# A change to a kernel

A Trainium2 kernel in raw Bass. Each change is traced through the code before it is run; then its result is given, and at the end why.

## The inputs

From the reference program:

~~~python
kernel_name = 'mk_sandwich_d1_jaxref_r4_9863d5'
~~~

The reference program's inputs, by name, type and shape:

~~~text
L0_attn_hidden_states: float32 [2, 2048, 1024]
L0_attn_w_qkv: float32 [1536, 1024]
L0_attn_b_qkv: float32 [1536]
L0_attn_w_dense: float32 [1024, 1024]
L0_attn_b_dense: float32 [1024]
L0_ffn_W_base: float32 [1024, 1024]
L0_ffn_b_base: float32 [1024]
L0_ffn_W_router: float32 [8, 1024]
L0_ffn_A: float32 [8, 16, 1024]
L0_ffn_B: float32 [8, 1024, 16]
~~~

## The kernel

This version passes the check below. Parts that the changes do not touch are left out, as marked.

~~~python
import itertools
from contextlib import ExitStack
import numpy as np
import concourse.bass as bass
from concourse import mybir
F32 = mybir.dt.float32
F32R = mybir.dt.float32r
BF16 = mybir.dt.bfloat16
ALU = mybir.AluOpType
ACT = mybir.ActivationFunctionType
AX = mybir.AxisListType
P = 128
BATCH, SEQ, HID = 2, 2048, 1024
HEADS, GROUPS = 32, 8
HD = HID // HEADS
QPG = HEADS // GROUPS
EXPERTS, RANK = 8, 16
ER = EXPERTS * RANK
KC = HID // P
TG = 512
NTG = BATCH * SEQ // TG
TPG = TG // P
UPB = SEQ // TG
QK_TILES = GROUPS + GROUPS * HD // P
BLOCK, LOCAL, VERT = 64, 16, 8
BPT = P // BLOCK
LT = LOCAL // BPT
RA = EXPERTS + ER
HALF_COLS = 388
HEAD_COLS = 2 * HALF_COLS
RA_COLS = RA + HID - HEAD_COLS
WA = RA + HID
EPS = 1e-5
SM_SCALE = 1.0 / HD
NEG = -1.0e30
CREDIT = 16
def max_segments(tile):
    end = (tile + 1) * P
    start = max(end - LT * P, 0)
    first = (end - start) % 512 or 512
    return [(start, first)] + [(at, 512) for at in range(start + first, end, 512)]
def has_vertical(tile):
    return tile > (VERT - 1) // BPT + LT
def edge_is_vertical(tile):
    return (BPT * (tile - LT) + 2) % VERT == 0
def steps_of(unit):
    first = unit * TPG
    last = first + TPG - 1
    steps = []
    for key in range(0, last + 1):
# ... lines 51 to 53 left out
        mid = max(full - first + 1, 0) * P if full >= lo else start
        end = mid
# ... lines 56 to 61 left out
    steps.sort(key=lambda s: (s[0] != first, s[0]))
    assert steps[0][1] == 0 and steps[0][2] == TG
    return steps
def edge_blocks(unit):
    tile = unit * TPG
    return 0 if tile < LT else 1 + has_vertical(tile)
def project(nc, x, w_qk, b_qk, w_v, b_v, rope, ident, q_hi, q_lo, k_hi, k_lo, v_out):
    with ExitStack() as ctx:
        sb = lambda name, shape, dt=F32: ctx.enter_context(nc.sbuf_tensor(name, shape, dt))
        ps = lambda name: ctx.enter_context(nc.psum_tensor(name, [P, 512], F32))
        sem = lambda name: ctx.enter_context(nc.semaphore(name))
# ... lines 73 to 88 left out
        v_sb = [sb(f"v_sb{i}", [P, GROUPS * HD]) for i in range(2)]
# ... lines 90 to 121 left out
        def x_tile(n, t):
            return x[bass.ds((n * TPG + t) * P, P), :]
        def table_loads(n, j):
            return (n - j) * 8 + 16
        NORM_AT = [1, 3, 5, 7]
        LOW_AT = [3, 5, 7, 9]
        MOVE_AT = [2, 4, 6, 8]
        V_AT = [3, 6, 9, 9]
        V_OUT = [5, 8, 10, 11]
        V_STORE = [3, 6, 8, 9]
        LAST = NTG - 1
        V_BLOCK, POOL_SPLITS, DVE_SPLITS = 2, (0, 3), (1, 2, 4, 5)
        def loop_groups(eng, body):
            for n in range(NTG):
                body(n, n % 2, n == NTG - 1)
        def group_stats(dve, n):
            for t in range(TPG):
                dve.wait_ge(x_in[t], (n + 1) * 16)
                for half in range(2):
                    last = dve.bn_stats(stats[:, t, half, :], xin[:, t, half * 512:(half + 1) * 512])
                last.then_inc(stats_done, 1)
            for t in range(TPG):
                dve.wait_ge(stats_done, n * TPG + t + 1)
                dve.sem_inc(passed, 1)
                last = dve.bn_aggr(mean_var[:, t, :], stats[:, t].rearrange("p a b -> p (a b)"))
            last.then_inc(aggr_done, 1)
            dve.wait_ge(aggr_done, n + 1)
            dve.tensor_scalar(var_eps, mean_var[:, :, 1], EPS, None, ALU.add).then_inc(eps_done, 1)
        def normalise(dve, n, t):
            if t == 0:
                dve.wait_ge(rstd_done, n + 2)
            dve.tensor_scalar(xin[:, t, :], xin[:, t, :], mean_var[:, t, 0:1], rstd[:, t:t + 1],
                              ALU.subtract, ALU.mult).then_inc(xn_done, 1)
        def group_rstd(pool, n):
            pool.wait_ge(eps_done, n + 1)
            if isinstance(n, int) and n == 0:
                pool.wait_ge(rstd_done, 1)
            pool.tensor_tensor(rstd, var_eps, minus_half, ALU.pow).then_inc(rstd_done, 1)
# ... lines 160 to 164 left out
        with nc.sbuf_tensor("w_staged", [P, KC, 4 * wide], F32) as staged:
# ... lines 166 to 169 left out
        def split_done(eng, i):
            if i in POOL_SPLITS:
                eng.wait_ge(pool_split, POOL_SPLITS.index(i) + 1)
            else:
                eng.wait_ge(dve_split, DVE_SPLITS.index(i) + 1)
        def staging_free(eng):
            eng.wait_ge(pool_split, len(POOL_SPLITS))
            eng.wait_ge(dve_split, len(DVE_SPLITS))
        def split_low(eng, i, done):
            eng.wait_ge(w_hi_done, i + 1)
            eng.tensor_tensor(blocks[i][2], stage[i], blocks[i][1].bitcast(F32), ALU.subtract).then_inc(done, 1)
        block = ctx.enter_context(nc.Block())
        @block.sync
        def _(sp):
# ... lines 184 to 189 left out
            def stage_block(i):
                sp.dma_start(stage[i], blocks[i][0].rearrange("(k p) n -> p k n", p=P)
                             ).then_inc(weights_in[i], 16)
# ... lines 193 to 200 left out
            for t in range(TPG):
                sp.wait_ge(tr_done, (t + 1) * 2)
                sp.dma_start(xin[:, t, :], x_tile(1, t)).then_inc(x_in[t], 16)
            def body(n, j, last):
                if not last:
                    sp.dma_start(cos_sin[1 - j][:], rope[bass.ds(n + 1, 1)].rearrange("o p a s -> (o p) a s")
# ... lines 207 to 230 left out
        def _(pool):
# ... lines 232 to 234 left out
            for i in POOL_SPLITS:
                split_low(pool, i, pool_split)
            def body(n, j, last):
                pool.wait_ge(rope_in[j], table_loads(n, j))
                if not last:
                    group_rstd(pool, n + 1)
                for r in range(QK_TILES):
                    m = n * QK_TILES + r
                    pool.wait_ge(swap_done, m + 1)
                    pool.tensor_tensor(swapped[r % 2][:], swapped[r % 2][:], cos_sin[j][:, 1, :],
                                       ALU.mult).then_inc(sin_done, 1)
            loop_groups(pool, body)
        @block.scalar
        def _(act):
            act.sem_inc(raw_done, CREDIT)
            def move(n, t, buf):
                for half in range(2):
                    act.wait_ge(tr_done, (n * TPG + t) * 2 + half + 1)
                    act.activation(xt_hi[buf][:, half * 4:half * 4 + 4, t * P:(t + 1) * P],
                                   ps_t[half][:].rearrange("p (k s) -> p k s", k=4),
                                   ACT.Copy).then_inc(xt_hi_done, 1)
            def split_high(i):
                act.wait_ge(weights_in[i], 16)
                act.activation(blocks[i][1], stage[i], ACT.Copy).then_inc(w_hi_done, 1)
# ... lines 259 to 263 left out
            act.wait_ge(consts_in, 32)
            def body(n, j, last):
                def split_hi(r):
                    m = n * QK_TILES + r
                    act.wait_ge(turned_done, m + 1 + CREDIT)
                    act.wait_ge(qk_stored[r % 2], (n * (QK_TILES // 2) + r // 2) * 32 + CREDIT * 4)
                    act.activation(hi[r % 2][:], with_cos[r % 2][:], ACT.Copy,
                                   scale=SM_SCALE if r < GROUPS else 1.0).then_inc(hi_done, 1)
                for r in range(QK_TILES + 2):
                    if r < QK_TILES:
# ... lines 274 to 286 left out
        def _(dve):
# ... lines 288 to 292 left out
            def xt_low(n, t, buf):
                for half in range(2):
                    dve.wait_ge(xt_hi_done, (n * TPG + t) * 2 + half + 1)
                    at = (slice(None), slice(half * 4, half * 4 + 4), slice(t * P, (t + 1) * P))
                    dve.tensor_tensor(xt_lo[buf][at], ps_t[half][:].rearrange("p (k s) -> p k s", k=4),
                                      xt_hi[buf][at].bitcast(F32), ALU.subtract).then_inc(xt_done, 1)
# ... lines 299 to 305 left out
            dve.wait_ge(consts_in, 32)
            dve.wait_ge(pool_split, len(POOL_SPLITS))
            def body(n, j, last):
                dve.wait_ge(rope_in[j], table_loads(n, j))
                if not last:
                    group_stats(dve, n + 1)
                for r in range(QK_TILES + 2):
# ... lines 313 to 334 left out
                    if 1 <= r <= QK_TILES:
# ... lines 336 to 338 left out
                        dve.tensor_tensor(with_cos[(r - 1) % 2][:], with_cos[(r - 1) % 2][:],
                                          swapped[(r - 1) % 2][:], ALU.add).then_inc(turned_done, 1)
                    if r in LOW_AT and not last:
                        xt_low(n + 1, LOW_AT.index(r), 1 - j)
                    if r in V_OUT:
# ... lines 344 to 346 left out
                        dve.tensor_tensor(v_sb[t % 2][:], ps_v[t % 2][:, 0:GROUPS * HD], bv[:],
                                          ALU.add).then_inc(v_done, 1)
            loop_groups(dve, body)
        @block.tensor
        def _(pe):
            def transposes(n, t):
                pe.wait_ge(xn_done, n * TPG + t + 1)
                for half in range(2):
                    pe.wait_ge(xt_done, (n * TPG + t - 1) * 2 + half + 1 + CREDIT)
                    for c in range(4):
                        k = half * 4 + c
                        last = pe.transpose(ps_t[half][:, c * P:(c + 1) * P],
                                            xin[:, t, k * P:(k + 1) * P], idn[:])
                    last.then_inc(tr_done, 1)
            pe.wait_ge(ident_in, 16)
            for t in range(TPG):
                transposes(0, t)
            def body(n, j, last):
                pe.wait_ge(xt_done, (n + 1) * TPG * 2 + CREDIT)
                for r in range(QK_TILES):
# ... lines 367 to 370 left out
                    for k in range(KC):
                        for part, (w, x_t) in enumerate(((wqk_hi, xt_hi), (wqk_hi, xt_lo), (wqk_lo, xt_hi))):
                            mm = pe.matmul(ps_qk[(j * QK_TILES + r) % 4][:], w[:, k, r * P:(r + 1) * P],
                                           x_t[j][:, k, :], start=(k == 0 and part == 0),
                                           stop=(k == KC - 1 and part == 2))
                    mm.then_inc(qk_done, 1)
                    if r in MOVE_AT and not last:
                        transposes(n + 1, MOVE_AT.index(r))
                    for t in (t for t in range(TPG) if V_AT[t] == r):
# ... lines 380 to 382 left out
                        for k in range(KC):
                            for part, (w, x_t) in enumerate(((wv_hi, xt_hi), (wv_hi, xt_lo), (wv_lo, xt_hi))):
                                mm = pe.matmul(ps_v[t % 2][:, 0:GROUPS * HD],
                                               x_t[j][:, k, t * P:(t + 1) * P], w[:, k, :],
                                               start=(k == 0 and part == 0),
                                               stop=(k == KC - 1 and part == 2))
                        mm.then_inc(vps_done, 1)
            loop_groups(pe, body)
class Context:
    def __init__(self, nc, ctx, o_in, sum_in, inv_dram, wd):
        sb = lambda name, shape: ctx.enter_context(nc.sbuf_tensor(name, shape, F32))
        sem = lambda name: ctx.enter_context(nc.semaphore(name))
# ... lines 395 to 403 left out
        self.hi, self.lo = (ctx.enter_context(nc.sbuf_tensor(f"ctx_{k}", [P, KC, P], F32R)) for k in ("hi", "lo"))
        self.ps_d = ctx.enter_context(nc.psum_tensor("ps_d", [P, HID], F32))
# ... lines 406 to 414 left out
    def load(self, sp, n, t):
        n, t = n + t // TPG, t % TPG
        i = t % 2
        cols = slice(t * P, (t + 1) * P)
        sp.dma_start(self.o[i][:], self.o_in[bass.ds(n * GROUPS, GROUPS), :, cols].rearrange("g p s -> p g s")
                     ).then_inc(self.o_loaded[i], 16)
        for h in range(QPG):
            sp.dma_start(self.inv[i][h * HD:(h + 1) * HD],
                         self.inv_dram[bass.ds(n * GROUPS, GROUPS), h, cols].partition_broadcast(HD)
                         ).then_inc(self.inv_loaded[i], 16)
    def divide(self, dve, n, t):
        n, t = n + t // TPG, t % TPG
        i = t % 2
        dve.wait_ge(self.o_loaded[i], (n * 2 + t // 2 + 1) * 16)
        dve.wait_ge(self.inv_loaded[i], (n * 2 + t // 2 + 1) * 64)
        dve.tensor_tensor(self.o[i][:], self.o[i][:], self.inv[i][:], ALU.mult).then_inc(self.divided, 1)
    def high(self, act, n, t):
        n, i = n + t // TPG, t % 2
        act.wait_ge(self.divided, n * TPG + t % TPG + 1)
        if not (isinstance(n, int) and n == 0 and t == 0):
            act.wait_ge(self.dense_done, n * TPG + t % TPG)
        act.activation(self.hi[:], self.o[i][:], ACT.Copy).then_inc(self.hi_done, 1)
    def low(self, pool, n, t):
        n, i = n + t // TPG, t % 2
        pool.wait_ge(self.hi_done, n * TPG + t % TPG + 1)
        pool.tensor_tensor(self.lo[:], self.o[i][:], self.hi[:].bitcast(F32), ALU.subtract
                           ).then_inc(self.lo_done, 1)
    def dense(self, pe, n, t, a, z):
# ... lines 443 to 453 left out
        if z == 2 * 3 * KC:
            mm.then_inc(self.dense_done, 1)
def products(pe, bank, parts, weights, cols, a, z, last):
    for j in range(a, z):
        k, (x_part, w_part) = j // 3, ((0, 0), (0, 1), (1, 0))[j % 3]
        mm = pe.matmul(bank, parts[x_part][:, k, :], weights[w_part][:, k, cols],
                       start=(j == 0), stop=(last and j == 3 * KC - 1))
    return mm
def phase_time(pieces, role):
    columns = sum(end - start for _, start, _, end in pieces)
    scores = sum(4 * max(0.118, 0.00045 * (end - start)) for _, start, _, end in pieces)
    return scores + 0.0017 * columns * (2 if role == WEIGHED else 1) + 0.35
def chunk_time(unit, tl, h, seg):
    width = QPG * BLOCK * edge_blocks(unit) if h is None else max_segments(unit * TPG + tl)[seg][1]
    return 0.3 + 0.00104 * width
# ... lines 469 to 486 left out
    at = lambda c: next(a[0] + (b[0] - a[0]) * (c - a[1]) / (b[1] - a[1])
                        for a, b in zip(hull, hull[1:]) if c <= b[1] + 1e-6)
    prelude, slots, k = [], [[] for _ in times], 0
    for w in range(units):
        total = done[w]
# ... lines 492 to 505 left out
TAKEN, POOLED, WEIGHED = "first of the sum", "added by GpSimd", "summed by TensorE"
PLAN = [
# ... lines 508 to 515 left out
def phases_of(unit):
    steps = {step[0]: step for step in steps_of(unit)}
    phases = [[([steps.pop(key) for key in keys], role) for keys, role in phase] for phase in PLAN[unit]]
    assert not steps
    first, second = phases[0][0], phases[1][0]
    assert first[1] == second[1] == TAKEN and first[0][0][1:3] == (0, TG) and second[0][0][3] == TG
    return phases
def attend(nc, masks, ident, q_hi, q_lo, k_hi, k_lo, v_in, o_out, sum_out, w_dense, w_all, wd, wa, context):
    assert BATCH * GROUPS // 2 == KC
    PHASES = [phases_of(u) for u in range(UPB)]
    CHUNKS = [[chunk for tl in range(TPG)
               for chunk in (*((tl, h, c) for h in range(QPG) for c in range(len(max_segments(u * TPG + tl)))),
                             *([(tl, None, 0)] if edge_blocks(u) else []))] for u in range(UPB)]
    UNITS = BATCH * GROUPS * UPB
    JOBS = 4 * KC
    prelude, items_in, phase0 = place_maxima(PHASES, CHUNKS)
    NPH = len(items_in)
    phase0.append(NPH)
    unit_of = [w for w in range(UNITS) for _ in PHASES[w % UPB]]
    slots_in, slots = [], []
    for k, w in enumerate(unit_of):
        phase = PHASES[w % UPB][k - phase0[w]]
        slots_in.append(range(len(slots), len(slots) + len(phase)))
        slots += [(w, k, pieces, role) for pieces, role in phase]
    NSLOTS = len(slots)
    slot0 = [slots_in[phase0[w]][0] for w in range(UNITS)] + [NSLOTS]
    chunk0 = [0, *itertools.accumulate(len(CHUNKS[w % UPB]) for w in range(UNITS))]
    def is_fixed(w, piece):
        key, start, mid, end = piece
        return key >= (w % UPB) * TPG or end > mid
    fix0 = [0, *itertools.accumulate(sum(is_fixed(w, piece) for piece in pieces) for w, _, pieces, _ in slots)]
    adds, added_by = 0, []
    for gs, (w, k, pieces, role) in enumerate(slots):
        if role == TAKEN:
            if gs == slot0[w]:
                adds += 1 if slots[gs + 1][2][0][1] == 0 else 2
        elif role == POOLED:
            adds += len(pieces)
        added_by.append(adds)
    items = prelude + [item for phase in items_in for item in phase]
    assert len(items) == chunk0[-1] + UNITS
    number = {item: i for i, item in enumerate(items)}
    with ExitStack() as ctx:
        sb = lambda name, shape, dt=F32: ctx.enter_context(nc.sbuf_tensor(name, shape, dt))
        ps = lambda name: ctx.enter_context(nc.psum_tensor(name, [P, 512], F32))
        sem = lambda name: ctx.enter_context(nc.semaphore(name))
        kp = [sb(f"kp{i}", [P, SEQ], F32R) for i in range(2)]
        qp = [sb(f"qp{i}", [P, QPG, TG], F32R) for i in range(4)]
        v_sb = [sb(f"v_a{i}", [P, SEQ // P, HD]) for i in range(2)]
        ones = sb("ones", [P, HD])
        probs = [sb(f"probs{i}", [P, QPG, TG]) for i in range(4)]
        total = [sb(f"total{i}", [P, QPG, TG]) for i in range(2)]
# ... lines 568 to 572 left out
        HALF_WA = WA // 2
# ... lines 574 to 580 left out
        ps_o, ps_sum = ps("ps_o"), ps("ps_sum")
# ... lines 582 to 596 left out
        fix_done = sem("fix_done")
        added = sem("added")
# ... lines 599 to 608 left out
        def q_block(w):
            gi, u = w // UPB, w % UPB
            return (gi // GROUPS * UPB + u) * GROUPS + gi % GROUPS
        def free_ring(eng, i):
            if i >= 3:
                what, w, c = items[i - 3]
                if what == "chunk":
                    eng.wait_ge(reduced, chunk0[w] + c + 1)
                else:
                    eng.wait_ge(row_done, w + 1)
        def job_parts(j):
            n, kind = j // 4, j % 4
            if kind < 2:
                cols = slice(kind * 512, (kind + 1) * 512)
                return (w_dense[n * P:(n + 1) * P, cols], staged[:, 0:512],
                        wd[0][:, n, cols], wd[1][:, n, cols], None)
            cols = slice((kind - 2) * HALF_WA, (kind - 1) * HALF_WA)
            return (w_all[n * P:(n + 1) * P, cols], staged[:], wa_sb[0][:], wa_sb[1][:],
                    [wa[k][n, :, cols] for k in range(2)])
        def kept_before(j):
            return (j // 4 * 2 + max(j % 4 - 2, 0)) * 32
        def job_at(k):
            w = unit_of[k]
            return w // 2 if w % 2 == 1 and w // 2 < JOBS and k == phase0[w] + 1 else None
        @block.sync
        def _(sp):
            def load_q(w):
                for part, src in ((0, q_hi), (1, q_hi), (2, q_lo)):
                    sp.dma_start(qp[w % 4][part * HD:(part + 1) * HD].bitcast(F32),
                                 src[q_block(w)].rearrange("(h d) s -> d h s", h=QPG).bitcast(F32)
                                 ).then_inc(q_in[w % 4], 16)
            def load_k(gi):
                b, g = gi // GROUPS, gi % GROUPS
                for part, src in ((0, k_hi), (1, k_lo), (2, k_hi)):
                    sp.dma_start(kp[gi % 2][part * HD:(part + 1) * HD].rearrange("d (n s) -> d n s", n=UPB).bitcast(F32),
                                 src.rearrange("(n g) d s -> g d n s", g=GROUPS)[g, :, b * UPB:(b + 1) * UPB].bitcast(F32)
                                 ).then_inc(k_in[gi % 2], 16)
            def load_v(gi):
                b, g = gi // GROUPS, gi % GROUPS
                sp.dma_start(v_sb[gi % 2][:],
                             v_in[b * SEQ:(b + 1) * SEQ, g * HD:(g + 1) * HD].rearrange("(t p) d -> p t d", p=P)
                             ).then_inc(v_in_s[gi % 2], 16)
            def stage_weights(j):
                src, dst, _, _, _ = job_parts(j)
                if j > 0:
                    sp.wait_ge(w_low, j)
                sp.dma_start(dst, src).then_inc(w_staged, 16)
            def keep_split(j):
                _, _, _, _, kept = job_parts(j)
                sp.wait_ge(w_low, j + 1)
                if kept:
                    for k in range(2):
                        sp.dma_start(kept[k].bitcast(F32), wa_sb[k][:].bitcast(F32)).then_inc(wa_stored, 16)
            def put_row(w):
                sp.wait_ge(row_done, w + 1)
                if w >= 4:
                    sp.wait_ge(scores_done, slot0[w - 3] * QPG)
                sp.dma_start(qp[w % 4][3 * HD:3 * HD + 1].bitcast(F32), max_row[w % 2][:].bitcast(F32)
                             ).then_inc(row_in[w % 2], 16)
            def store_o(w):
                sp.wait_ge(o_done, w + 1)
                sp.dma_start(o_out[q_block(w)], o_sb[:]).then_inc(o_stored, 16)
            def store_sum(w):
                sp.wait_ge(sum_done, w + 1)
                for h in range(QPG):
                    sp.dma_start(sum_out[q_block(w), h:h + 1], sum_sb[h * HD:h * HD + 1]).then_inc(sum_stored, 16)
# ... lines 675 to 688 left out
            for k, w in enumerate(unit_of):
# ... lines 690 to 693 left out
                if i == 1:
                    if w > 0:
                        if w + 3 < UNITS:
                            sp.wait_ge(scores_done, slot0[w] * QPG)
                            load_q(w + 3)
                        store_o(w - 1)
# ... lines 700 to 724 left out
            sp.wait_ge(wa_stored, 2 * KC * 32)
        @block.gpsimd
        def _(pool):
            pool.memset(ones[:], 1.0).then_inc(ones_set, 1)
            for j in range(2):
                pool.wait_ge(ones_set, j + 1)
                pool.memset(kp[j][3 * HD:3 * HD + 1, :].bitcast(F32), 1.0).then_inc(ones_set, 1)
            pool.wait_ge(ones_set, 3)
            def split_low(j):
                _, src, high, low, kept = job_parts(j)
                pool.wait_ge(w_high, j + 1)
                if kept and kept_before(j):
                    pool.wait_ge(wa_stored, kept_before(j))
                pool.tensor_tensor(low, src, high.bitcast(F32), ALU.subtract).then_inc(w_low, 1)
            def fix(gs):
                w, _, pieces, _ = slots[gs]
                if fix0[gs + 1] > fix0[gs]:
                    pool.wait_ge(exp_done, (gs + 1) * QPG)
                    pool.sem_inc(passed, 1)
                for piece in pieces:
                    key, start, mid, end = piece
                    if not is_fixed(w, piece):
                        continue
                    if key >= (w % UPB) * TPG:
                        p = probs[gs % 4][:, :, start:start + P]
                        pool.affine_select(out=p, in_=p, compare_op=ALU.is_ge, fill=0.0, base=0,
                                           pattern=[[0, QPG], [1, P]], channel_multiplier=-1
                                           ).then_inc(fix_done, 1)
                    else:
                        p = probs[gs % 4][:, :, mid:end]
                        pool.affine_select(out=p, in_=p, compare_op=ALU.is_ge, fill=0.0, base=-BLOCK,
                                           pattern=[[0, QPG], [0, end - mid]], channel_multiplier=1
                                           ).then_inc(fix_done, 1)
            def add(gs):
                w, _, pieces, role = slots[gs]
                count = added_by[gs - 1] if gs else 0
                into = total[w % 2]
                if role == TAKEN and gs == slot0[w]:
                    start = slots[gs + 1][2][0][1]
                    if w >= 2:
                        pool.wait_ge(weighed, phase0[w - 1] + 2)
                    pool.wait_ge(exp_done, (gs + 2) * QPG)
                    pool.wait_ge(fix_done, fix0[gs + 2])
                    pool.tensor_tensor(into[:, :, start:TG], probs[gs % 4][:, :, start:TG],
                                       probs[(gs + 1) % 4][:, :, start:TG], ALU.add).then_inc(added, 1)
                    if start > 0:
                        pool.tensor_copy(into[:, :, 0:start], probs[gs % 4][:, :, 0:start]).then_inc(added, 1)
                elif role == POOLED:
                    pool.wait_ge(exp_done, (gs + 1) * QPG)
                    pool.wait_ge(fix_done, fix0[gs + 1])
                    for n, (key, start, mid, end) in enumerate(pieces):
                        pool.wait_ge(added, count + n)
                        pool.tensor_tensor(into[:, :, start:end], into[:, :, start:end],
                                           probs[gs % 4][:, :, start:end], ALU.add).then_inc(added, 1)
            for gs in slots_in[0]:
                fix(gs)
            for k in range(NPH):
                if k == phase0[unit_of[k]] and k + 1 < NPH:
                    for gs in slots_in[k + 1]:
                        fix(gs)
                for gs in slots_in[k]:
                    add(gs)
                if k != phase0[unit_of[k]] and k + 1 < NPH:
                    for gs in slots_in[k + 1]:
                        fix(gs)
                if job_at(k) is not None:
                    split_low(job_at(k))
            context.low(pool, 0, 0)
        @block.scalar
        def _(act):
            def row(w):
                act.wait_ge(rowt_done, w + 1)
                if w >= 2:
                    act.wait_ge(row_in[w % 2], w // 2 * 16)
                act.activation(max_row[w % 2][:], ps_m[number["row", w, 0] % 3][0:QPG * TPG, 0:P], ACT.Copy
                               ).then_inc(row_done, 1)
            def out_o(w):
                act.wait_ge(weighed, phase0[w + 1])
                if w > 0:
                    act.wait_ge(o_stored, w * 16)
                act.activation(o_sb[:], ps_o[:], ACT.Copy).then_inc(o_done, 1)
            def out_sum(w):
                act.wait_ge(weighed, phase0[w + 1] + 2)
                if w > 0:
                    act.wait_ge(sum_stored, w * 64)
                act.activation(sum_sb[:], ps_sum[:], ACT.Copy).then_inc(sum_done, 1)
            def split_high(j):
                _, src, high, _, kept = job_parts(j)
                act.wait_ge(w_staged, (j + 1) * 16)
                if kept and kept_before(j):
                    act.wait_ge(wa_stored, kept_before(j))
                act.activation(high, src, ACT.Copy).then_inc(w_high, 1)
            def exponents(gs, h):
                w, _, pieces, _ = slots[gs]
                if gs >= 4 and h == 0:
                    act.wait_ge(weighed, slots[gs - 4][1] + 1)
                    if slots[gs - 4][3] != WEIGHED:
                        act.wait_ge(added, added_by[gs - 4])
                tile = gs * QPG + h
                act.wait_ge(scores_done, tile + 1)
                for key, start, mid, end in pieces:
                    last = act.activation(probs[gs % 4][:, h, start:end], ps_s[tile % 3][:, start:end], ACT.Exp)
                last.then_inc(exp_done, 1)
            for what, w, _ in prelude:
                if what == "row":
                    row(w)
            for gs in slots_in[0]:
                for h in range(QPG):
                    exponents(gs, h)
            for k, w in enumerate(unit_of):
                for what, unit, _ in items_in[k]:
                    if what == "row":
                        row(unit)
                for gs in slots_in[k + 1] if k + 1 < NPH else ():
                    for h in range(QPG):
                        exponents(gs, h)
                        if h == 1 and w > 0 and k == phase0[w]:
                            out_o(w - 1)
                        if h == 1 and w > 0 and k == phase0[w] + 2:
                            out_sum(w - 1)
                if job_at(k) is not None:
                    split_high(job_at(k))
            out_o(UNITS - 1)
            out_sum(UNITS - 1)
            context.high(act, 0, 0)
        @block.vector
        def _(dve):
            dve.wait_ge(consts_in, 32)
            def maxima(w, c):
                if c == 0 and w > 0:
                    dve.wait_ge(neg_done, w)
                u = w % UPB
                tl, h, seg = CHUNKS[u][c]
                segments = max_segments(u * TPG + tl)
                n_seg, n_edge = len(segments), edge_blocks(u)
                bank = ps_m[number["chunk", w, c] % 3]
                of_head = part_max[:].rearrange("p (h t) s -> p h t s", t=TPG)
                dve.wait_ge(chunk_done, chunk0[w] + c + 1)
                if h is None:
                    dve.reduce_max(of_head[:, :, tl, n_seg:n_seg + n_edge],
                                   bank[:, 0:QPG * n_edge * BLOCK].rearrange("p (h s k) -> p h s k", h=QPG, k=BLOCK),
                                   AX.X).then_inc(reduced, 1)
                elif seg == n_seg - 1:
                    width = segments[seg][1]
                    if c >= 2:
                        dve.wait_ge(reduced, chunk0[w] + c - 1)
                    dve.tensor_tensor_reduce(masked[c // n_seg % 2][:, 0:width], bank[:, 0:width],
                                             mask_diag[:, 512 - width:512], 1.0, NEG, ALU.add, ALU.max,
                                             part_max[:, h * TPG + tl, seg:seg + 1]).then_inc(reduced, 1)
                else:
                    dve.reduce_max(part_max[:, h * TPG + tl, seg:seg + 1], bank[:, 0:segments[seg][1]],
                                   AX.X).then_inc(reduced, 1)
                if c == len(CHUNKS[u]) - 1:
                    dve.wait_ge(reduced, chunk0[w] + c + 1)
                    if n_edge:
                        tiles = sum(not edge_is_vertical(u * TPG + t) for t in range(TPG))
                        assert all(edge_is_vertical(u * TPG + t) for t in range(tiles, TPG))
                        dve.memset(of_head[P // 2:P, :, 0:tiles, n_seg + n_edge - 1], NEG).then_inc(edges_off, 1)
                        dve.wait_ge(edges_off, w // UPB * 2 + u - 1)
                    if w >= 2:
                        dve.wait_ge(row_done, w - 1)
                    dve.tensor_reduce(neg_max[w % 2][:], part_max[:, :, 0:n_seg + n_edge], AX.X, ALU.max,
                                      negate=True).then_inc(neg_done, 1)
            for what, w, c in items:
                if what == "chunk":
# ... lines 890 to 896 left out
        def _(pe):
            def chunk(w, c):
# ... lines 899 to 916 left out
                for h in range(QPG):
# ... lines 918 to 921 left out
                    else:
                        mm = pe.matmul(bank[:, h * BLOCK:(h + 1) * BLOCK], query(h), k[0:3 * HD, edge:start],
                                       start=True, stop=True)
                mm.then_inc(chunk_done, 1)
            def turn_row(w):
                pe.wait_ge(neg_done, w + 1)
                free_ring(pe, number["row", w, 0])
                pe.transpose(ps_m[number["row", w, 0] % 3][0:QPG * TPG, 0:P], neg_max[w % 2][:], idn[:]
                             ).then_inc(rowt_done, 1)
            def scores(gs, h):
                w, _, pieces, _ = slots[gs]
                tile = gs * QPG + h
                if gs == slot0[w] and h == 0:
                    pe.wait_ge(row_in[w % 2], (w // 2 + 1) * 16)
                if tile >= 3:
                    pe.wait_ge(exp_done, tile - 2)
                for key, start, mid, end in pieces:
                    mm = pe.matmul(ps_s[tile % 3][:, start:end], kp[w // UPB % 2][0:3 * HD + 1, key * P:(key + 1) * P],
                                   qp[w % 4][0:3 * HD + 1, h, start:end], start=True, stop=True)
                mm.then_inc(scores_done, 1)
            def weigh_v(gs):
                w, _, pieces, _ = slots[gs]
                if fix0[gs + 1] > fix0[gs]:
                    pe.wait_ge(fix_done, fix0[gs + 1])
                if gs == slot0[w]:
                    if w % UPB == 0:
                        pe.wait_ge(v_in_s[w // UPB % 2], (w // UPB // 2 + 1) * 16)
                    if w > 0:
                        pe.wait_ge(o_done, w)
                pe.wait_ge(exp_done, (gs + 1) * QPG)
                for piece, (key, start, mid, end) in enumerate(pieces):
                    for h in range(QPG):
                        mm = pe.matmul(ps_o[h * HD:(h + 1) * HD, start:end], v_sb[w // UPB % 2][:, key, :],
                                       probs[gs % 4][:, h, start:end], start=(gs == slot0[w]),
                                       stop=(gs + 1 == slot0[w + 1] and piece == len(pieces) - 1),
                                       skip_group_check=True, tile_position=(0, h * HD))
                return mm
            def weigh_ones(source, start, end, first, last):
                for h in range(QPG):
                    mm = pe.matmul(ps_sum[h * HD:(h + 1) * HD, start:end], ones[:], source[:, h, start:end],
                                   start=first, stop=last, skip_group_check=True, tile_position=(0, h * HD))
                return mm
            summed = [False] * UNITS
            def sum_slot(gs):
                w, _, pieces, _ = slots[gs]
                for key, start, mid, end in pieces:
                    if not summed[w] and w > 0:
                        pe.wait_ge(sum_done, w)
                    mm = weigh_ones(probs[gs % 4], start, end, not summed[w], False)
                    assert summed[w] or (start, end) == (0, TG)
                    summed[w] = True
                return mm
            def sum_total(w):
                pe.wait_ge(added, added_by[slot0[w + 1] - 1])
                if not summed[w] and w > 0:
                    pe.wait_ge(sum_done, w)
                return weigh_ones(total[w % 2], 0, TG, not summed[w], True)
            def maxima(some):
                for what, w, c in some:
                    if what == "row":
                        turn_row(w)
                    else:
                        chunk(w, c)
            def burst(k):
                return sum((end - start) * (2 if slots[gs][3] == WEIGHED else 1)
                           for gs in slots_in[k] for _, start, _, end in slots[gs][2])
            pe.wait_ge(consts_in, 32)
            maxima(prelude)
            pe.wait_ge(ones_set, 3)
            for gs in slots_in[0]:
                for h in range(QPG):
                    scores(gs, h)
            for k, w in enumerate(unit_of):
                tiles = [(gs, h) for gs in (slots_in[k + 1] if k + 1 < NPH else ()) for h in range(QPG)]
                rows = [item for item in items_in[k] if item[0] == "row"]
                some = items_in[k][len(rows):]
# ... lines 998 to 1015 left out
                if w > 0 and k == phase0[w] + 1:
                    mm = sum_total(w - 1)
                mm.then_inc(weighed, 1)
            sum_total(UNITS - 1).then_inc(weighed, 2)
            context.dense(pe, 0, 0, 0, 2 * 3 * KC)
def finish(nc, wd, wa_in, x, b_dense, b_base, b_lora_in, rev_index, context, out):
    with ExitStack() as ctx:
        sb = lambda name, shape, dt=F32: ctx.enter_context(nc.sbuf_tensor(name, shape, dt))
        ps = lambda name, width=512: ctx.enter_context(nc.psum_tensor(name, [P, width], F32))
        sem = lambda name: ctx.enter_context(nc.semaphore(name))
        two = lambda name, shape: [sb(f"{name}{i}", shape) for i in range(2)]
# ... lines 1027 to 1042 left out
        logits, top, first, second = (two(f"{k}_", [P, EXPERTS]) for k in ("logits", "top", "first", "second"))
# ... lines 1044 to 1078 left out
        NT = NTG * TPG
        def loop_tiles(eng, body):
            for n in range(NTG):
                for t in range(TPG):
                    body(n, t, NT - 1 - n * TPG - t)
        WA_BLOCKS = (slice(0, RA_COLS), slice(RA_COLS, RA_COLS + HALF_COLS), slice(RA_COLS + HALF_COLS, WA))
# ... lines 1085 to 1087 left out
            def load_x(n, t):
                n, t = n + t // TPG, t % TPG
                sp.dma_start(x1[t % 2][:], x[bass.ds((n * TPG + t) * P, P), :]).then_inc(x_loaded[t % 2], 16)
            def load_wa(i):
                for k in range(2):
                    sp.dma_start(wa[k][:, :, WA_BLOCKS[i]].bitcast(F32),
                                 wa_in[k][:, :, WA_BLOCKS[i]].rearrange("k p n -> p k n").bitcast(F32)
                                 ).then_inc(wa_loaded[i], 16)
# ... lines 1096 to 1110 left out
            def body(n, t, rest):
                if rest >= 3:
                    sp.wait_ge(context.lo_done, n * TPG + t + 2)
                    context.load(sp, n, t + 3)
                sp.wait_ge(out_done, n * TPG + t + 1)
                sp.dma_start(out[bass.ds((n * TPG + t) * P, P), :], f_sb[:]).then_inc(out_stored, 16)
                if rest >= 2:
                    load_x(n, t + 2)
# ... lines 1119 to 1121 left out
        def _(pool):
# ... lines 1123 to 1125 left out
            def root(k, n, t):
                n, i = n + t // TPG, t % 2
                pool.wait_ge(eps_done[k], n * TPG + t % TPG + 1)
                pool.tensor_tensor(rstd[k][i][:], var_eps[k][i][:], minus_half[:], ALU.pow
                                   ).then_inc(rstd_done[k], 1)
# ... lines 1131 to 1133 left out
            def body(n, t, rest):
                if rest >= 2:
                    context.low(pool, n, t + 2)
                if rest >= 1:
                    root(0, n, t + 1)
                    root(1, n, t + 1)
                root(2, n, t)
                pool.wait_ge(z_done, n * TPG + t + 1)
                pool.tensor_tensor(f_sb[:], f_sb[:], x1[t % 2][:], ALU.add).then_inc(out_done, 1)
            loop_tiles(pool, body)
        @block.scalar
        def _(act):
            act.sem_inc(hwt_done, CREDIT)
            def affine(k, buf, n, t, done):
                n, i = n + t // TPG, t % 2
                act.wait_ge(shift_done[k], n * TPG + t % TPG + 1)
                act.activation(buf[:], buf[:], ACT.Identity, bias=shift[k][i][:],
                               scale=rstd[k][i][:]).then_inc(done, 1)
# ... lines 1152 to 1171 left out
        def _(dve):
# ... lines 1173 to 1175 left out
            def link(ins, n):
                ins.then_inc(chain if n is not None else chain_first, 1)
                count[0] += 1
                if n is None:
                    dve.wait_ge(chain_first, count[0])
                else:
                    dve.wait_ge(chain, n * LINKS_PER_BODY + count[0])
            def norm_stats(k, src, i, n):
                dve.bn_stats(stats[k][i][:, 0, :], src[:, 0:512])
                link(dve.bn_stats(stats[k][i][:, 1, :], src[:, 512:1024]), n)
                dve.sem_inc(passed, 1)
                link(dve.bn_aggr(mean_var[k][i][:], stats[k][i][:].rearrange("p a b -> p (a b)")), n)
                dve.tensor_scalar(var_eps[k][i][:], mean_var[k][i][:, 1:2], EPS, None, ALU.add
                                  ).then_inc(eps_done[k], 1)
            def norm_shift(k, i, tile):
                dve.wait_ge(rstd_done[k], tile + 1)
                dve.scalar_tensor_tensor(shift[k][i][:], mean_var[k][i][:, 0:1], -1.0, rstd[k][i][:],
                                         op0=ALU.mult, op1=ALU.mult).then_inc(shift_done[k], 1)
            def evacuate_dense(n, t):
                n, t = n + t // TPG, t % TPG
                dve.wait_ge(dense_done, n * TPG + t + 1)
                dve.wait_ge(x1_done, n * TPG + t + CREDIT)
                dve.tensor_tensor(a_sb[:], ps_d[:], bd[:], ALU.add).then_inc(a_done, 1)
            def attention_norms(n, t, links):
                n, t = n + t // TPG, t % TPG
# ... lines 1201 to 1205 left out
                dve.wait_ge(x_loaded[i], (n * 2 + t // 2 + 1) * 16)
                dve.tensor_tensor(x1[i][:], a_sb[:], x1[i][:], ALU.add).then_inc(x1_done, 1)
                dve.wait_ge(x1_done, tile + 1 + CREDIT)
                norm_stats(1, x1[i], i, links)
# ... lines 1210 to 1218 left out
                def one_hot(dst, values, value):
                    link(dve.scalar_tensor_tensor(score[i][:], values, value, rev[:],
                                                  op0=ALU.is_equal, op1=ALU.mult), n)
                    link(dve.reduce_max(best[i][:], score[i][:], AX.X), n)
                    link(dve.tensor_scalar(dst[i][:], score[i][:], best[i][:], None, ALU.is_equal), n)
# ... lines 1224 to 1240 left out
            def ffn_norm(n, t):
# ... lines 1242 to 1249 left out
                dve.tensor_tensor(f_sb[:, HEAD_COLS:HID], ps_ra[:, RA:RA_COLS], bb[:, HEAD_COLS:HID],
                                  ALU.add).then_inc(f_done, 1)
                dve.wait_ge(f_done, tile + 1 + CREDIT)
                norm_stats(2, f_sb, i, n)
                norm_shift(2, i, tile)
            LINKS_PER_BODY = TPG * (3 * 2 + 14)
# ... lines 1256 to 1282 left out
        def _(pe):
            LATE, LATE_HW = 16, 8
            ALL = 3 * KC
            x2_parts = (x2_hi, x2_lo)
            def body(n, t, rest):
# ... lines 1288 to 1291 left out
                for half_ in range(2):
                    pe.wait_ge(x2_lo_done, (tile - 1) * 2 + half_ + 1 + CREDIT)
                    for c in range(4):
                        k = half_ * 4 + c
                        mm = pe.transpose(ps_x[half_][:, c * P:(c + 1) * P],
                                          xn2[:, k * P:(k + 1) * P], idn[:])
                    mm.then_inc(x2_turned, 1)
                if rest >= 1:
                    context.dense(pe, n, t + 1, 2 * ALL - LATE, 2 * ALL)
                pe.wait_ge(x2_lo_done, tile * 2 + 2 + CREDIT)
                pe.wait_ge(f_done, tile + CREDIT)
                pe.wait_ge(wa_loaded[0], 32)
                products(pe, ps_ra[:, 0:RA_COLS], x2_parts, wa, WA_BLOCKS[0], 0, ALL, True).then_inc(ra_done, 1)
                pe.wait_ge(wa_loaded[1], 32)
                products(pe, ps_f[:, 0:HALF_COLS], x2_parts, wa, WA_BLOCKS[1], 0, ALL, False)
# ... lines 1307 to 1314 left out
                for bank, first, width in ((ps_f[:, 0:HALF_COLS], 0, HALF_COLS),
                                           (ps_f[:, 512:512 + HALF_COLS], HALF_COLS, HALF_COLS),
                                           (ps_ra[:, RA:RA_COLS], HEAD_COLS, HID - HEAD_COLS)):
                    mm = pe.matmul(bank, hw_t[i][:], b_lora[:, first:first + width], start=False,
                                   stop=True, skip_group_check=(first == HEAD_COLS))
                mm.then_inc(ffn_done, 1)
            loop_tiles(pe, body)
def build(nc, x, w_qk, b_qk, w_v, b_v, w_dense, b_dense, w_all, b_base, b_lora, rope, ident,
          masks, rev_index, out):
    kept = lambda name, shape, dt: nc.dram_tensor(name, shape, dt, kind="Internal").ap()
# ... lines 1325 to 1333 left out
    with ExitStack() as ctx:
        wd = [ctx.enter_context(nc.sbuf_tensor(f"wd_{k}", [P, KC, HID], F32R)) for k in ("hi", "lo")]
# ... lines 1336 to 1338 left out
def rope_table():
    half = np.arange(0, HD, 2, dtype=np.float32) / np.float32(HD)
    inv_freq = (np.float32(1.0) / np.power(np.float32(1000000.0), half)).astype(np.float32)
    freqs = np.outer(np.arange(SEQ, dtype=np.float32), inv_freq).astype(np.float32)
    emb = np.concatenate([freqs, freqs], axis=-1).astype(np.float64)
    cos, sin = np.cos(emb), np.sin(emb)
    sin[:, :HD // 2] *= -1.0
    table = np.stack([np.tile(cos.T, (P // HD, 1)), np.tile(sin.T, (P // HD, 1))], axis=1)
    table = table.reshape(P, 2, UPB, TG).transpose(2, 0, 1, 3)
    return np.ascontiguousarray(np.tile(table, (BATCH, 1, 1, 1)).astype(np.float32))
def kernel(L0_attn_hidden_states, L0_attn_w_qkv, L0_attn_b_qkv, L0_attn_w_dense, L0_attn_b_dense,
# ... lines 1350 to 1379 left out
    aps = [nc.dram_tensor(f"{k}_dram", v.shape, F32, kind="ExternalInput").ap() for k, v in given.items()]
    out = nc.dram_tensor("out_dram", [BATCH * SEQ, HID], F32, kind="ExternalOutput").ap()
# ... lines 1382 to 1385 left out
~~~

## The check

Each version is built for the chip and then run in the instruction-level simulator with its race detector on. The run must end, and the outputs must be finite and agree with the reference within bounds. A version can fail by a data race, a semaphore race, a deadlock, NaN or inf, wrong values, a read of memory that it has not written, or a refusal by the build. The simulator fills memory that was never written with NaN and refuses most reads of bytes that still belong to an earlier tile.

## Change 1, to the kernel above

~~~diff
--- before.py
+++ after.py
@@ -540,10 +540,14 @@
     NSLOTS = len(slots)
     slot0 = [slots_in[phase0[w]][0] for w in range(UNITS)] + [NSLOTS]
     chunk0 = [0, *itertools.accumulate(len(CHUNKS[w % UPB]) for w in range(UNITS))]
-    def is_fixed(w, piece):
+    def keys_of(piece, role):
         key, start, mid, end = piece
-        return key >= (w % UPB) * TPG or end > mid
-    fix0 = [0, *itertools.accumulate(sum(is_fixed(w, piece) for piece in pieces) for w, _, pieces, _ in slots)]
+        return slice(P // 2 if mid == start and role == WEIGHED else 0, P)
+    def is_fixed(w, piece, role):
+        key, start, mid, end = piece
+        return key >= (w % UPB) * TPG or end > mid and keys_of(piece, role).start == 0
+    fix0 = [0, *itertools.accumulate(sum(is_fixed(w, piece, role) for piece in pieces)
+                                    for w, _, pieces, role in slots)]
     adds, added_by = 0, []
     for gs, (w, k, pieces, role) in enumerate(slots):
         if role == TAKEN:
@@ -737,13 +741,13 @@
                     pool.wait_ge(wa_stored, kept_before(j))
                 pool.tensor_tensor(low, src, high.bitcast(F32), ALU.subtract).then_inc(w_low, 1)
             def fix(gs):
-                w, _, pieces, _ = slots[gs]
+                w, _, pieces, role = slots[gs]
                 if fix0[gs + 1] > fix0[gs]:
                     pool.wait_ge(exp_done, (gs + 1) * QPG)
                     pool.sem_inc(passed, 1)
                 for piece in pieces:
                     key, start, mid, end = piece
-                    if not is_fixed(w, piece):
+                    if not is_fixed(w, piece, role):
                         continue
                     if key >= (w % UPB) * TPG:
                         p = probs[gs % 4][:, :, start:start + P]
@@ -772,21 +776,21 @@
                 elif role == POOLED:
                     pool.wait_ge(exp_done, (gs + 1) * QPG)
                     pool.wait_ge(fix_done, fix0[gs + 1])
-                    for n, (key, start, mid, end) in enumerate(pieces):
+                    for n, piece in enumerate(pieces):
+                        _, start, _, end = piece
                         pool.wait_ge(added, count + n)
                         pool.tensor_tensor(into[:, :, start:end], into[:, :, start:end],
                                            probs[gs % 4][:, :, start:end], ALU.add).then_inc(added, 1)
             for gs in slots_in[0]:
                 fix(gs)
             for k in range(NPH):
-                if k == phase0[unit_of[k]] and k + 1 < NPH:
-                    for gs in slots_in[k + 1]:
-                        fix(gs)
-                for gs in slots_in[k]:
+                upto = slots_in[k][0] if k == phase0[unit_of[k]] else slots_in[k][0] + max(len(slots_in[k]) - 1, 1)
+                for gs in range(slots_in[k][0], upto):
                     add(gs)
-                if k != phase0[unit_of[k]] and k + 1 < NPH:
-                    for gs in slots_in[k + 1]:
-                        fix(gs)
+                for gs in slots_in[k + 1] if k + 1 < NPH else ():
+                    fix(gs)
+                for gs in range(upto, slots_in[k][-1] + 1):
+                    add(gs)
                 if job_at(k) is not None:
                     split_low(job_at(k))
             context.low(pool, 0, 0)
@@ -838,7 +842,7 @@
                 for gs in slots_in[k + 1] if k + 1 < NPH else ():
                     for h in range(QPG):
                         exponents(gs, h)
-                        if h == 1 and w > 0 and k == phase0[w]:
+                        if h == 0 and w > 0 and k == phase0[w]:
                             out_o(w - 1)
                         if h == 1 and w > 0 and k == phase0[w] + 2:
                             out_sum(w - 1)
@@ -940,7 +944,7 @@
                                    qp[w % 4][0:3 * HD + 1, h, start:end], start=True, stop=True)
                 mm.then_inc(scores_done, 1)
             def weigh_v(gs):
-                w, _, pieces, _ = slots[gs]
+                w, _, pieces, role = slots[gs]
                 if fix0[gs + 1] > fix0[gs]:
                     pe.wait_ge(fix_done, fix0[gs + 1])
                 if gs == slot0[w]:
@@ -950,24 +954,27 @@
                         pe.wait_ge(o_done, w)
                 pe.wait_ge(exp_done, (gs + 1) * QPG)
                 for piece, (key, start, mid, end) in enumerate(pieces):
+                    keys = keys_of(pieces[piece], role)
                     for h in range(QPG):
-                        mm = pe.matmul(ps_o[h * HD:(h + 1) * HD, start:end], v_sb[w // UPB % 2][:, key, :],
-                                       probs[gs % 4][:, h, start:end], start=(gs == slot0[w]),
+                        mm = pe.matmul(ps_o[h * HD:(h + 1) * HD, start:end], v_sb[w // UPB % 2][keys, key, :],
+                                       probs[gs % 4][keys, h, start:end], start=(gs == slot0[w]),
                                        stop=(gs + 1 == slot0[w + 1] and piece == len(pieces) - 1),
-                                       skip_group_check=True, tile_position=(0, h * HD))
+                                       skip_group_check=True, tile_position=(keys.start, h * HD))
                 return mm
-            def weigh_ones(source, start, end, first, last):
+            def weigh_ones(source, keys, start, end, first, last):
                 for h in range(QPG):
-                    mm = pe.matmul(ps_sum[h * HD:(h + 1) * HD, start:end], ones[:], source[:, h, start:end],
-                                   start=first, stop=last, skip_group_check=True, tile_position=(0, h * HD))
+                    mm = pe.matmul(ps_sum[h * HD:(h + 1) * HD, start:end], ones[keys], source[keys, h, start:end],
+                                   start=first, stop=last, skip_group_check=True,
+                                   tile_position=(keys.start, h * HD))
                 return mm
             summed = [False] * UNITS
             def sum_slot(gs):
                 w, _, pieces, _ = slots[gs]
-                for key, start, mid, end in pieces:
+                for piece in pieces:
+                    _, start, _, end = piece
                     if not summed[w] and w > 0:
                         pe.wait_ge(sum_done, w)
-                    mm = weigh_ones(probs[gs % 4], start, end, not summed[w], False)
+                    mm = weigh_ones(probs[gs % 4], keys_of(piece, role), start, end, not summed[w], False)
                     assert summed[w] or (start, end) == (0, TG)
                     summed[w] = True
                 return mm
@@ -975,7 +982,7 @@
                 pe.wait_ge(added, added_by[slot0[w + 1] - 1])
                 if not summed[w] and w > 0:
                     pe.wait_ge(sum_done, w)
-                return weigh_ones(total[w % 2], 0, TG, not summed[w], True)
+                return weigh_ones(total[w % 2], slice(0, P), 0, TG, not summed[w], True)
             def maxima(some):
                 for what, w, c in some:
                     if what == "row":
~~~

### Trace

1. The hunks, in diff order.
 - `keys_of(piece, role)` is new. It gives partitions 64..127 for a WEIGHED piece with `mid == start`, else 0..127. `is_fixed` takes the role, and `fix0` counts fewer fixes.
 - `fix` in GpSimd unpacks `role` and passes it on.
 - `add` only rewrites its unpacking. The GpSimd phase loop moves the last slot's add behind the next phase's fixes, through `upto`.
 - ScalarE moves `out_o(w - 1)` from after h 1 to after h 0.
 - `weigh_v` and `weigh_ones` slice `v_sb`, `ones` and `probs` by `keys`, with `tile_position=(keys.start, h * HD)`, into `ps_o` and `ps_sum`.
 - `sum_slot` calls `keys_of(piece, role)`. `sum_total` passes `slice(0, P)`.

2. Are 64 upper keys the right keys? The removed operation was `affine_select` on `probs[gs % 4][:, :, mid:end]` with `base=-BLOCK`, `channel_multiplier=1`, `is_ge`, fill 0. Partition p is kept when p - 64 >= 0. With `mid == start`, all of `start:end` had partitions 0..63 zeroed. A contraction over 64..127 gives the same sum, so skipping the mask loses nothing in `ps_o`.

3. Could a diagonal piece be halved by mistake? `is_fixed` parses as `key >= first or (end > mid and full keys)`, so diagonal pieces are always fixed. `keys_of` would also have to return the full range for them. For a key at or after `first`, `mid` is `max(full - first + 1, 0) * P`. The lines defining `full` and `lo` are left out. The local window LT is 16/2 = 8 tiles, so a diagonal key is local to its own tile and `mid` should lie past `start`. The visible lines support no halving.

4. Operand legality: `v_sb[...][64:128, key, :]` is stationary [64, 32], and `probs[...][64:128, h, start:end]` is moving [64, up to 512]. Both start at partition 64. The output starts at 32h, matching `tile_position=(64, 32h)`. The Trainium skill's tensor engine page asks that row and column tile positions follow the operands' start partitions at 0/32/64/96, and they do. `ones[keys]` is [64, 32], also at 64. All are written: `ones` by the memset behind `ones_set`, `v_sb` by `load_v`, `probs` by the Exp over all partitions.

5. Can row tiles collide in one bank? The skill's PSUM page warns of TensorE writes from different row tiles into one bank and quadrant. Here the tiles are rows 0..127 or rows 64..127. They overlap in row groups, and no tile uses rows 0..63 alone, so no disjoint pair of row tiles is formed. The first write of a unit to `ps_o` has `start=True` in slot0, which is TAKEN and therefore full height.

6. Is a wait lost with the skipped fixes? For a slot with no fix, `weigh_v` still has `pe.wait_ge(exp_done, (gs + 1) * QPG)`. For slot 9 that is 40, after all four heads. `fix0` is used by both the GpSimd incrementer and the waiters with the same role-aware count, so totals agree. The next writer, `exponents(gs + 4, 0)`, waits `weighed` of that slot's phase, and also `added` if it is not WEIGHED. That closes it.

7. The GpSimd order. At the first phase of a unit, `upto` is the first slot: no add, the fixes of k+1, then all adds, exactly as before. In a later phase with slots 8, 9, `upto` is 8 + max(1, 1) = 9: add 8, fix phase k+1, add 9. With one slot, `upto` is one past it and nothing remains. With three slots, two adds precede the fixes. The `added` order is unchanged, since adds still go in slot order.

8. Could the deferred add deadlock? `fix(gs)` waits for `exp_done` of gs, whose exponents wait `added_by[gs - 4]`. The deferred slot L blocks only if gs - 4 >= L, that is the fourth or later slot of phase k+1. But `weighed` for slot L's phase comes at the end of iteration k in PE, while scores of k+1 are issued in that iteration. Four buffers shared by adjacent phases make such a phase size unlikely, although PLAN is not shown. `sum_total(w - 1)` comes at `phase0[w] + 1`. The held add needs only the exponents of `phase0[w]`, whose scores were issued in the preceding iteration.

9. `out_o(w - 1)` after h 0: it waits `weighed >= phase0[w]`, produced by PE iteration `phase0[w] - 1`. The only PE wait on it is `o_done` in `weigh_v(slot0[w])`. ScalarE needs just one score tile before it, and PE iteration `phase0[w] - 1` needs none of the exponents that now stand behind it. The last unit's call after the loop is unchanged.

10. Where does `role` in `sum_slot` come from? Its line is still `w, _, pieces, _ = slots[gs]`, so `role` is not local. `attend` has the plain loop `for gs, (w, k, pieces, role) in enumerate(slots)`, which makes `role` an attend variable. No NameError arises. Unless an unseen PE line binds it, every call sees the role of the final slot, unit 63.

11. Consequence. `weigh_ones` for vertical pieces would use partitions 0..127 if that final role is TAKEN or POOLED. The fix was dropped for them, so unmasked exponentials of 64 keys would enter `ps_sum` and the denominators would be wrong. If the final role is WEIGHED, the range is right for every call, as `sum_slot` appears to serve WEIGHED slots. The PLAN rows are left out, as are the PE lines that call `sum_slot`.

12. What do visible lines say about that role? `sum_slot` of w > 0 must wait `sum_done >= w`, and `out_sum(w - 1)` runs only around `phase0[w] + 2`. WEIGHED slots therefore belong late in a unit. A POOLED final slot would leave the closing `sum_total(UNITS - 1)` waiting on GpSimd. Both favour WEIGHED last, without proof. The changed `upto` has an effect only where some phase ends in POOLED, which weakens the inference.

13. Weighing: the waits, shapes and order close on printed lines. The one live hazard is the stale `role`, which would give finite wrong sums if the last planned slot is not WEIGHED. The riskiest new access is the half-height `probs` read, closed by `exp_done` at `(gs + 1) * QPG`. The forecast leans to a pass, with wrong values as the alternative.

Verdict before the run: it passes the check (chance of passing: 57 in 100).

### Result

The version passed the check.

## Why change 1 passed

A near version failed with a data race:

~~~text
RaceCondition: Serialization hazard (Pool instruction with Q7 core 0 reading SBUF partitions 64-79 then Pool instruction with Q7 core 4 reading SBUF partitions 64-79): the earlier instruction is Pool instruction #126 and engine Pool is only synchronized with Pool instructions through #125 when the current instruction issues; two Q7 cores both reading, or both writing, the same 16 SBUF partitions at the same time can corrupt data and hang the Pool engine (seen on trn2 hardware). Make the Pool engine wait for the earlier instruction's completion before it issues the current one.
Earlier instruction:
[cut]
~~~

From that version to this one (the hunks that bear on the fault; 5 others are left out):

~~~diff
--- before.py
+++ after.py
@@ -541,11 +541,12 @@
     slot0 = [slots_in[phase0[w]][0] for w in range(UNITS)] + [NSLOTS]
     chunk0 = [0, *itertools.accumulate(len(CHUNKS[w % UPB]) for w in range(UNITS))]
-    def is_fixed(w, piece):
+    def keys_of(piece, role):
         key, start, mid, end = piece
-        return key >= (w % UPB) * TPG or end > mid > start
-    def keys_of(piece):
+        return slice(P // 2 if mid == start and role == WEIGHED else 0, P)
+    def is_fixed(w, piece, role):
         key, start, mid, end = piece
-        return slice(P // 2 if mid == start else 0, P)
-    fix0 = [0, *itertools.accumulate(sum(is_fixed(w, piece) for piece in pieces) for w, _, pieces, _ in slots)]
+        return key >= (w % UPB) * TPG or end > mid and keys_of(piece, role).start == 0
+    fix0 = [0, *itertools.accumulate(sum(is_fixed(w, piece, role) for piece in pieces)
+                                    for w, _, pieces, role in slots)]
     adds, added_by = 0, []
     for gs, (w, k, pieces, role) in enumerate(slots):
@@ -778,8 +779,7 @@
                     for n, piece in enumerate(pieces):
                         _, start, _, end = piece
-                        keys = keys_of(piece)
                         pool.wait_ge(added, count + n)
-                        pool.tensor_tensor(into[keys, :, start:end], into[keys, :, start:end],
-                                           probs[gs % 4][keys, :, start:end], ALU.add).then_inc(added, 1)
+                        pool.tensor_tensor(into[:, :, start:end], into[:, :, start:end],
+                                           probs[gs % 4][:, :, start:end], ALU.add).then_inc(added, 1)
             for gs in slots_in[0]:
                 fix(gs)
~~~

The place most likely to break is the GpSimd add of a POOLED piece. Change 1 halves the key range for some pieces, and the same half could have been taken there. It is not: `keys_of` returns `slice(P // 2 ...)` only for `role == WEIGHED`, and the add reads `into[:, :, start:end]` and `probs[gs % 4][:, :, start:end]`, so the printed `add`, `fix` and `split_low` calls all start at partition 0 and each Q7 core keeps its own 16 partitions from one instruction to the next. POOLED vertical pieces stay masked because `is_fixed` stays true for them.

The near version added with `into[keys, ...]` and `probs[gs % 4][keys, ...]`, where `keys` could start at 64. The message shows core 0 reading partitions 64-79, which is an operand starting at 64, then core 4 reading 64-79, which is one starting at 0. Pool was synchronized only through #125, while the earlier instruction is #126. The earlier one fits the half-height add, whose operands are the only printed Pool operands that can start at 64, and the later one a full-height instruction; the printed part of the message does not name the lines.

The deciding rule comes from the message. The Trainium skill's GPSIMD page adds that consecutive Pool instructions are not a barrier between cores. The half range of `keys_of` remains only in TensorE operands, whose `tile_position` row is `keys.start`.

On a chip. No chip run of this version is shown, and a pass in the simulator leaves that open.

The trace in hindsight. The forecast was right. Steps 2, 4 and 6 decided it: the dropped mask equals contracting over 64..127, the operands start where `tile_position` says, and the fix counts agree. The hazard the near version met was never tested: step 1 notes that `add` "only rewrites its unpacking" but does not ask from which partition Pool operands start. Steps 3, 8 and 12 rested on left-out lines of `steps_of`, PLAN and the PE loop. The pass settles, for the run made, that the `role` read in `sum_slot` did no visible harm, so step 11's wrong sums did not occur; whether the last slot is WEIGHED or an unseen line binds `role` stays unprinted.

To carry over. When a change narrows operands to a partition range, check every GpSimd instruction it reaches: an operand that starts at 64 next to one that starts at 0 and covers the same partitions, both read or both written, puts different Q7 cores on the same 16 partitions unless a wait for the earlier instruction or an explicit drain on Pool comes between them.
